# A change to a kernel

A Trainium2 kernel in Tile. Each change is traced through the code before it is run; then its result is given, and at the end why.

## The kernel

This version passes the check below. Parts that the changes do not touch are left out, as marked.

~~~python
import heapq
import itertools
import math
from collections import defaultdict, deque
from contextlib import ExitStack
import numpy as np
import concourse.bass as bass
import concourse.tile as tile
from concourse import mybir
from concourse.masks import make_identity
from concourse._compat import with_exitstack
F = mybir.dt.float32
I32 = mybir.dt.int32
AF = mybir.ActivationFunctionType
ALU = mybir.AluOpType
AX = mybir.AxisListType
PSUM = bass.MemoryType.PSUM
DRAM = bass.MemoryType.DRAM
P = 128
S = 256
D = 256
H = 16
DH = 16
FF = 1024
NE = 8
HID = 64
# ... lines 27 to 30 left out
PE, DVE, ACT, POOL, SP = "PE", "DVE", "ACT", "POOL", "SP"
DMA = "DMA"
DVE2 = "DVE2"
# ... lines 34 to 40 left out
BF = mybir.dt.bfloat16
# ... lines 42 to 150 left out
    assert all(p.done for p in parts)
# ... lines 152 to 181 left out
def network(ctx: ExitStack, tc: tile.TileContext, a: dict, out: bass.AP):
    nc = tc.nc
    T = out.shape[0]
    B = T // S
    NT = T // P
    CAP = -(-T // 4)
    NSL = NE * CAP
    CBLK = min(512, CAP)
    QT_ = CBLK // P
    cst = ctx.enter_context(tc.tile_pool(name="cst", bufs=1))
    dpool = ctx.enter_context(tc.tile_pool(name="dpool", bufs=1, space=DRAM))
    h2buf = dpool.tile([T, D], F, name="h2buf")
# ... lines 194 to 200 left out
    ident = cst.tile([P, P], F, name="ident")
    make_identity(nc, ident)
    ones = cst.tile([P, P], F, name="ones")
    nc.gpsimd.memset(ones, 1.0)
    negh = cst.tile([P, 1], F, name="negh")
    nc.gpsimd.memset(negh, -0.5)
    cols = cst.tile([P, N_COLS], F, name="cols")
    nc.sync.dma_start(cols, a["cols"])
    condT = cst.tile([P, B], F, name="condT")
    nc.sync.dma_start(condT, a["condT"])
    L_all = cst.tile([P, NT, NE], F, name="L_all")
    styc = cst.tile([P, 2, B], F, name="styc")
    demc = cst.tile([P, B, 2], F, name="demc")
# ... lines 214 to 221 left out
    def load_w(pool, name, n, rows=D, tag=None):
        k = rows // P
# ... lines 224 to 235 left out
    def normalize(o, x2, mv, rstd):
        for t in range(2):
            nc.vector.tensor_scalar(
                o[:, t, :], x2[:, t, :], mv[:, t, 0:1], rstd[:, t : t + 1], ALU.subtract, ALU.mult
# ... lines 240 to 254 left out
    def project(ps, xT, w, n0=0):
        for t in range(2):
            for c in range(2):
                nc.tensor.matmul(
                    ps[:, t, :], xT[:, c, t * P : (t + 1) * P], w[:, c, n0 : n0 + D],
# ... lines 260 to 266 left out
    def get(r, name, shape=None, dtype=F):
        pool, own, turns = rings[r]
        yield turns
        return pool.tile(shape or own, dtype, name=name, tag=r)
    def back(r):
        return "back", rings[r][2]
# ... lines 273 to 275 left out
        ps = yield from get("mm", "mm", TS)
# ... lines 277 to 308 left out
    def condition_tables(l, w, style, demod, d2, n, at=0.0):
        yield None, at
# ... lines 311 to 319 left out
        w2 = yield from get("sh", "w2")
        s2 = sm.tile([P, 2, B], F, name="s2", bufs=2)
        ps = yield from get("mm", "mm", [P, 2, B])
# ... lines 323 to 333 left out
        nc.vector.tensor_mul(w2, w, w)
        nc.vector.tensor_mul(s2, style, style)
        ps = yield from get("mm", "mm", [P, 2, B])
        yield PE, 1.8
        for m in range(2):
            for c in range(2):
                nc.tensor.matmul(
                    ps[:, m, :], w2[:, c, m * P : (m + 1) * P], s2[:, c, :], start=(c == 0), stop=(c == 1)
# ... lines 342 to 350 left out
    def demodulation(demod, d2, b0, b1, after=None, at=0.0):
        if after is not None:
            yield "join", after
            yield None, at
# ... lines 355 to 377 left out
    W3 = [P, NT, NE]
    SLAB = P // NE
    NSB = -(-NT // SLAB)
    AT1 = 8
    i8b = cst.tile([P, P, 2], BF, name="i8b")
    prow = cst.tile([P, 1], F, name="prow")
    none = cst.tile([P, 1], F, name="none")
    place = cst.tile([P, CAP // P], F, name="place")
    ttb = cst.tile([P, NT], BF, name="ttb")
    rev = cst.tile([P, NE], F, name="rev")
    utb = cst.tile([P, P], BF, name="utb")
    e8b = cst.tile([P, NE], BF, name="e8b")
    oneb = cst.tile([P, 1], BF, name="oneb")
    before = cst.tile([P, NSB, NT * NE], BF, name="before")
    def numbers():
        yield None, 300.0
        io = yield from get("sh", "io", [P, P, 2], I32)
# ... lines 395 to 399 left out
        nc.vector.tensor_scalar(rev, io[:, :NE, 0], -1.0, float(NE), ALU.mult, ALU.add)
        yield back("sh")
        io = yield from get("sh", "io", [P, 2, P], I32)
        yield POOL, 0.3
        nc.gpsimd.iota(io[:, 0, :NT], [[1, NT]], base=0, channel_multiplier=0)
        nc.gpsimd.iota(io[:, 1, :1], [[1, 1]], base=0, channel_multiplier=1)
        yield ACT, 0.5
        nc.scalar.copy(ttb, io[:, 0, :NT])
        nc.scalar.copy(prow, io[:, 1, :1])
        nc.scalar.activation(none, io[:, 1, :1], AF.Copy, bias=float(T))
        yield POOL, 1.0
        nc.gpsimd.memset(oneb, 1.0)
        nc.gpsimd.affine_select(
            utb, oneb.to_broadcast([P, P]), [[1, P]], ALU.is_ge, 0.0, base=0, channel_multiplier=-1
        )
        nc.gpsimd.iota(io[:, 0, :NE], [[-1, NE]], base=P, channel_multiplier=1)
        yield DVE, 0.4
        nc.vector.tensor_single_scalar(io[:, 0, :NE], io[:, 0, :NE], NE - 1, ALU.bitwise_and)
        nc.vector.tensor_scalar(e8b, io[:, 0, :NE], 0.0, None, ALU.is_equal)
        nc.gpsimd.iota(io[:, 1, : CAP // P], [[P, CAP // P]], base=0, channel_multiplier=1)
        yield ACT, 0.3
        nc.scalar.copy(place, io[:, 1, : CAP // P])
        yield back("sh")
        for n in range(NSB):
            yield POOL, 1.2
            nc.gpsimd.affine_select(
                before[:, n, :], e8b.unsqueeze(1).to_broadcast(W3),
                [[NE, NT], [1, NE]], ALU.is_gt, 0.0, base=-P * n, channel_multiplier=-1,
            )
    NHI = NSL // P
    LATE = 2 * min(4, B)
    firsts = cst.tile([P, 2, NT], F, name="firsts")
    nths = cst.tile([P, 2, NT], F, name="nths")
# ... lines 433 to 439 stand in the diff
        revb = rev.unsqueeze(1).to_broadcast(shape)
        lg = L_all[:, a:b, :]
        mk = [mbs[:, k, a * NE : b * NE].rearrange("p (t e) -> p t e", e=NE) for k in range(2)]
        for k in range(2):
            e3 = yield from get("sh", "e3", shape)
            if k == 1:
                l2 = yield from get("sh", "lg", shape)
                yield DVE2, 0.1 + W * 0.0095
# ... lines 448 to 450 left out
            def each(v):
                return v.unsqueeze(2).to_broadcast(shape)
            for n in range(5):
                yield DVE2 if n in (1, 2, 4) else DVE, 0.1 + W * 0.0095
                if n == 0:
                    nc.vector.tensor_reduce(top, lg, AX.X, ALU.max)
                elif n == 1:
                    nc.vector.tensor_tensor(e3, lg, each(top), ALU.is_equal)
                elif n == 2:
                    nc.vector.tensor_tensor(e3, e3, revb, ALU.mult)
                elif n == 3:
                    nc.vector.tensor_reduce(first, e3, AX.X, ALU.max)
                else:
                    nc.vector.tensor_tensor(mk[k], each(first), revb, ALU.is_equal)
            yield back("sh")
        yield back("sh")
    def places_of(a, b):
# ... lines 468 to 473 stand in the diff
            for n in range(n0, n1):
                nc.tensor.matmul(
                    cps[: wide[n], k, n : n + 1], mbs[:, k, n * P : n * P + wide[n]], oneb, start=True, stop=True
                )
        for n in range(n0, n1):
            yield DVE, 0.15
            nc.vector.tensor_copy(cntb[: wide[n], :, n], cps[: wide[n], :, n])
        yield back("mm")
        step = 2 if 2 * W * NE <= 512 else 1
# ... lines 483 to 495 stand in the diff
            nc.vector.tensor_tensor(e3, loc, mbs[:, k0 : k0 + step, a * NE : b * NE], ALU.mult)
            yield back("mm")
            yield DVE, 0.1 + step * W * 0.0095
            nc.vector.tensor_reduce(
                nths[:, k0 : k0 + step, a:b], e3.rearrange("p k (t e) -> p k t e", e=NE), AX.X, ALU.add
            )
            yield back("sh")
    def tokens_of(a, b, wide, into):
        W = b - a
        shape = [P, 2, 2, W]
        f = yield from get("sh", "hf", shape)
        i = yield from get("sh", "hi", shape, I32)
        hl = yield from get("sh", "hl", shape, BF)
# ... lines 509 to 515 stand in the diff
        nc.vector.tensor_single_scalar(i[:, 1], i[:, 0], P - 1, ALU.bitwise_and)
        nc.vector.tensor_single_scalar(i[:, 0], i[:, 0], 7, ALU.logical_shift_right)
# ... lines 518 to 532 stand in the diff
        def by_place(ol, oh, o1, k, t, w, before):
            yield ACT, 0.15 + 0.125 * w
            nc.scalar.activation(oh[:, :, 1, :, :], o1, AF.Copy, scale=prow)
            yield back("sh")
            if before is not None:
                yield "join", before
            yield from product(ol, oh, k, t, w)
        for k in range(2):
            for t in range(0, W, AT1):
                w = min(AT1, W - t)
                ol = yield from get("sh", "ol", [P, w // 2, P, 2], BF)
                o1 = yield from get("sh", "o1", [P, w // 2, NHI, 2], BF)
                oh = yield from get(wide, "oh", [P, w // 2, 2, NHI, 2], BF)
                def each(v, n):
                    return v.rearrange("p (g i) -> p g i", i=2).unsqueeze(2).to_broadcast([P, w // 2, n, 2])
                numbers_ = i8b.unsqueeze(1).to_broadcast([P, w // 2, P, 2])
                yield DVE2, 0.08 + 0.067 * w
                nc.vector.tensor_tensor(o1, numbers_[:, :, :NHI, :], each(hl[:, 0, k, t : t + w], NHI), ALU.is_equal)
                yield DVE2, 0.08 + 0.067 * w
                nc.vector.tensor_tensor(ol, numbers_, each(hl[:, 1, k, t : t + w], P), ALU.is_equal)
                yield DVE2, 0.08 + 0.067 * w
                nc.vector.tensor_tensor(oh[:, :, 0, :, :], o1, each(ttb[:, a + t : a + t + w], NHI), ALU.mult)
                last = Part(by_place(ol, oh, o1, k, t, w, last))
                yield last
        yield back("sh")
        yield "join", last
    def routed_early(sequences):
        for p in sequences[: B - LATE // 2]:
            yield "join", p
        for step in (choices_of, places_of):
# ... lines 563 to 570 stand in the diff
    def rowA(name):
        o, n = ROWS_A[name]
        return rowsA[:, o : o + n]
    def weight(name, n, k=2, p=P):
        return wA.tile([p, k, n], F, name="w_" + name)
    wqkv = {l: weight(f"wqkv{l}", 3 * D) for l in (1, 2)}
    wout = {l: weight(f"wo{l}", D) for l in (1, 2)}
    wg1, wdn, wr = weight("wg1", P), weight("wdn", HID), weight("wr", NE)
    wg2 = wA.tile([P, D], F, name="wg2")
# ... lines 580 to 586 left out
    def constants():
# ... lines 588 to 594 left out
        ps = yield from get("mm", "mm", [P, D])
# ... lines 596 to 606 left out
        nc.gpsimd.affine_select(hsel, ones[:, :8], [[-DH, 8]], ALU.is_ge, 0.0, base=0, channel_multiplier=1)
        nc.gpsimd.affine_select(hsel, hsel, [[DH, 8]], ALU.is_ge, 0.0, base=DH - 1, channel_multiplier=-1)
        yield DVE, 0.2
        nc.vector.tensor_reduce(evens, hsel.rearrange("p (i e) -> p e i", e=2), AX.X, ALU.add)
# ... lines 611 to 630 left out
    sm = pa.enter_context(tc.tile_pool(name="sm", bufs=8))
    vaug_turn = {1: Turns(1), 2: Turns(1)}
    answered = [Turns(0) for _ in range(B)]
    def windows(kk, j0, n):
        v = kk[:, :, j0 * DH : j0 * DH + D]
        return bass.AP(v.tensor, v.offset, [v.ap[0], v.ap[1], (DH, n), (1, D)])
    def head_softmax_attention(kk, o0, b, exact):
# ... lines 638 to 642 left out
        def weights(t, j0, n, t1=None):
            ts = slice(t, t + 1 if t1 is None else t1)
# ... lines 645 to 649 left out
            return bass.AP(v.tensor, v.offset + 9 * 0 + 8 + 8 * (j0 - 8), [v.ap[0], v.ap[1], (8, n), (9, H)])
        for j0 in range(0, 9, 4):
# ... lines 652 to 655 left out
            yield DVE2, 0.57 * n if w == D else 0.4
            nc.vector.tensor_tensor(
                pr, kk[:, :, :w].unsqueeze(2).to_broadcast([P, 2, n, w]), windows(kk, j0, n)[:, :, :, :w], ALU.mult
            )
            for t in range(2):
                yield DVE, 0.3 * n if w == D else 0.26
                nc.vector.tensor_reduce(
                    e[:, t, j0 : j0 + n, :] if exact
                    else e[:, t, 8 : 8 + w // DH, j0 : j0 + n].rearrange("p h j -> p j h"),
                    pr[:, t].rearrange("p j (h d) -> p j h d", d=DH), AX.X, ALU.add,
# ... lines 666 to 672 left out
        if exact:
# ... lines 674 to 677 left out
            nc.vector.tensor_reduce(mx, e.rearrange("p t j h -> p t h j"), AX.X, ALU.max)
            nc.vector.tensor_tensor(e, e, mx.unsqueeze(2).to_broadcast([P, 2, H, H]), ALU.subtract)
# ... lines 680 to 692 left out
        if exact:
            yield DVE, 1.5
            nc.vector.tensor_reduce(rs, e.rearrange("p t j h -> p t h j"), AX.X, ALU.add)
        else:
            rs2 = sm.tile([P, 2, H], F, name="rs2", bufs=3)
            yield DVE, 1.5
            nc.vector.tensor_reduce(rs, e[:, :, 8:, :8], AX.X, ALU.add)
            nc.vector.tensor_reduce(rs2, weights(0, 8, 8, 2).rearrange("p t j h -> p t h j"), AX.X, ALU.add)
# ... lines 701 to 703 left out
        def summed(t, one, two):
# ... lines 705 to 710 left out
            for n in (4, 2):
                yield DVE2, 0.1 + 0.27 * n
                nc.vector.tensor_tensor(one[:, :n], one[:, :n], one[:, n : 2 * n], ALU.add)
            yield DVE2, 0.8
            nc.vector.tensor_tensor(o0[:, t, :], one[:, 0], one[:, 1], ALU.add)
            o = o0[:, t, :].rearrange("p (h d) -> p h d", h=H)
            nc.vector.tensor_tensor(o, o, rs[:, t].unsqueeze(2).to_broadcast([P, H, DH]), ALU.mult)
            yield back("hp")
        if b < 2:
            acc = yield from get("mm", "mm", [P, 2, D])
            for t in range(2):
                for j0 in (0, 8):
                    pr = yield from get("hp", "hprod2")
                    yield DVE2, 2.3
                    nc.vector.tensor_tensor(
                        pr.rearrange("p j (h d) -> p j h d", d=DH),
                        weights(t, j0, 8)[:, 0].unsqueeze(3).to_broadcast([P, 8, H, DH]),
# ... lines 728 to 737 left out
                nc.vector.tensor_tensor(
                    o0[:, t, :].rearrange("p (h d) -> p h d", h=H), acc[:, t, :].rearrange("p (h d) -> p h d", h=H),
                    rs[:, t].unsqueeze(2).to_broadcast([P, H, DH]), ALU.mult,
# ... lines 741 to 744 left out
        for t in range(2):
            prs = []
            for j0 in (8, 0):
                pr = yield from get("hp", "hprod2")
                prs.append(pr)
                yield DVE2, 2.3
                nc.vector.tensor_tensor(
                    pr.rearrange("p j (h d) -> p j h d", d=DH),
                    weights(t, j0, 8)[:, 0].unsqueeze(3).to_broadcast([P, 8, H, DH]),
# ... lines 754 to 761 left out
    def cosine_queries_and_keys(hT, qT, kT):
        bqk = rowA("bqk1").rearrange("p (h d) -> p h d", d=DH)
        def normed(qk, n2):
# ... lines 765 to 767 left out
            yield DVE2, 0.7
            nc.vector.tensor_tensor(qk, qk, n2.unsqueeze(2).to_broadcast([P, 2 * H, DH]), ALU.mult)
        yield "stage", "queries by token"
        halves = []
        for t in range(2):
# ... lines 773 to 788 left out
            nc.vector.tensor_reduce(n2, sq, AX.X, ALU.add)
# ... lines 790 to 816 left out
        ps = yield from get("mm", "mm", TS)
# ... lines 818 to 827 left out
        ps = yield from get("mm", "mm", TS)
# ... lines 829 to 871 left out
        ps = yield from get("mm", "mm", TS)
# ... lines 873 to 877 left out
    def attention(l, hT, b, exact, beside=None):
# ... lines 879 to 893 left out
        if exact and l == 2:
            both = yield from get("hp", "both")
# ... lines 896 to 982 left out
        ps = yield from get("mm", "mm", TS)
# ... lines 984 to 1004 left out
    def adapter_weights(b, wd, wu):
        yield "stage", "adapter's weights"
        yield "join", adapter_part
        g1 = yield from get("sh", "dgbb", [P, 2 * HID])
        g2 = yield from get("sh", "ugbb", [P, 2 * D])
# ... lines 1010 to 1038 left out
    def add_bo2(c2):
        yield "stage", "bias"
        yield POOL, 1.3
        nc.gpsimd.tensor_tensor(c2, c2, rowA("bo2").unsqueeze(1).to_broadcast([P, 2, D]), ALU.add)
# ... lines 1043 to 1045 left out
    def sequence(b, exact):
# ... lines 1047 to 1058 left out
        ps = yield from get("mm", "mm", TS)
# ... lines 1060 to 1068 left out
        ps = yield from get("mm", "mm", [P, 2, D])
# ... lines 1070 to 1073 left out
        nc.scalar.copy(
            kk.rearrange("p t (r d) -> p t r d", r=2), ps.unsqueeze(2).to_broadcast([P, 2, 2, D])
# ... lines 1076 to 1085 left out
        ps = yield from get("mm", "mm", TS)
# ... lines 1087 to 1119 left out
        ps = yield from get("mm", "mm", [P, 2, D])
# ... lines 1121 to 1132 left out
        ps = yield from get("mm", "mm", TS)
# ... lines 1134 to 1146 left out
        ps = []
# ... lines 1148 to 1151 left out
        for t in range(2):
            r = slice(t * HID, (t + 1) * HID)
# ... lines 1154 to 1172 left out
        ps = yield from get("mm", "mm", [P, 2, D])
# ... lines 1174 to 1187 left out
        nc.sync.dma_start(h2buf[b * S : (b + 1) * S, :].rearrange("(t p) d -> p t d", p=P), xh)
        hT = yield from transposed(xh, "hT", scale=lambda c: col("ln2g", c), bias=lambda c: col("ln2b", c))
        yield back("sh")
        ps = yield from get("mm", "mm", [P, 2, NE])
# ... lines 1192 to 1213 left out
    again = wA.tile([1, 1], I32, name="again")
    def smallest(g, r):
# ... lines 1216 to 1219 left out
        nc.vector.tensor_scalar(okay, r, 1e-20, None, ALU.is_ge)
        yield DVE2, 0.5
        nc.vector.scalar_tensor_tensor(okay, r, 1e20, okay, ALU.is_le, ALU.mult)
        yield DVE, 0.4
        nc.vector.tensor_reduce(okmin[:, g : g + 1], okay, AX.XYZ, ALU.min)
        yield back("sh")
        yield back("sums")
    def moderate():
# ... lines 1228 to 1239 left out
        ps = yield from get("mm", "mm", [P, B // NR])
# ... lines 1241 to 1243 left out
        nc.vector.tensor_reduce(oksum, ps[0:1, :], AX.X, ALU.add)
# ... lines 1245 to 1259 left out
    wD = pb.enter_context(tc.tile_pool(name="wD", bufs=1))
# ... lines 1261 to 1265 left out
    sm = pb.enter_context(tc.tile_pool(name="smD", bufs=8))
    g12 = wD.tile([P, 2, NT], F, name="g12")
    gslot = wD.tile([P, NHI], F, name="gslot")
    grow = wD.tile([P, NHI], I32, name="grow")
    row = wD.tile([P, NHI], I32, name="row")
    tok = wD.tile([P, NHI], I32, name="tok")
    w_eff = wD.tile([P, 2, FF], F, name="w_eff")
    w_con = wD.tile([P, 8, D], F, name="w_con")
    b_eff = wD.tile([P, 8], F, name="b_eff")
    rowsD = wD.tile([P, N_ROWS_D], F, name="rowsD")
# ... lines 1276 to 1278 left out
    qacc = wD.tile([P, 2, 2 * 4 + 3], F, name="qacc")
    aphr = wD.tile([P, D], F, name="aphr")
    waq = {n: wD.tile([P, 2, D], F, name="wa_" + n) for n in ("aq", "ak")}
    abq = {n: wD.tile([P, 2], F, name="ab_" + n) for n in ("aq", "ak")}
    wphi, aphi = waq["aq"], abq["aq"]
    phs = wD.tile([P, 1], F, name="phs")
    bvec = wD.tile([P, 2, B], F, name="bvec")
    wcat = wD.tile([P, 8, D], F, name="wcat")
    bcon = wD.tile([P, D], F, name="bcon")
    ids = wD.tile([P, 3, NT], I32, name="ids")
    keep = 1.0 - 0.2
    def bc(v):
        return v.unsqueeze(2).to_broadcast(W3)
    def column(name, dtype=F):
        return wD.tile([P, NT], dtype, name=name)
    def column_h(name, dtype=F):
        return wD.tile([P, NHI], dtype, name=name)
# ... lines 1296 to 1302 stand in the diff
        counted = Part(ends())
# ... lines 1304 to 1348 stand in the diff
        nc.vector.tensor_copy(ti, to[:, 0])
        nc.vector.scalar_tensor_tensor(tq, to[:, 0], float(P), to[:, 1], ALU.mult, ALU.add)
        nc.vector.tensor_single_scalar(ti, ti, 1, ALU.bitwise_and)
        yield DVE, 1.0
        nc.vector.scalar_tensor_tensor(grow, late, float(T), tq, ALU.mult, ALU.add)
        nc.vector.tensor_copy(rf, ti)
        nc.vector.scalar_tensor_tensor(rf, rf, 1.0 - P, to[:, 1], ALU.mult, ALU.add)
        nc.vector.tensor_add(rf, rf, tq)
        nc.vector.scalar_tensor_tensor(rf, rf, none, used, ALU.subtract, ALU.mult)
        nc.vector.tensor_scalar(row, rf, none, None, ALU.add)
    def gates():
# ... lines 1360 to 1365 stand in the diff
        nc.scalar.activation(pr, pr, AF.Exp)
        yield DVE, 1.2
        nc.vector.tensor_reduce(sm_, pr, AX.X, ALU.add)
        nc.vector.reciprocal(sm_, sm_)
        yield DVE2, 0.7
        nc.vector.tensor_tensor(pr, pr, bc(sm_), ALU.mult)
# ... lines 1372 to 1385 stand in the diff
            yield DVE, 1.2
            nc.vector.tensor_reduce(g, e3, AX.X, ALU.add)
            nc.vector.scalar_tensor_tensor(g, s_, float(CAP), g, ALU.is_le, ALU.mult)
            gk.append(g)
        yield DVE, 1.4
        nc.vector.tensor_add(den, gk[0], gk[1])
        nc.vector.tensor_scalar_max(den, den, float(np.finfo(np.float32).eps))
        nc.vector.reciprocal(den, den)
        for k in range(2):
# ... lines 1395 to 1397 left out
        ps = yield from get("mm", "mm", [P, P])
        yield PE, 0.2
        nc.tensor.transpose(ps[: 2 * NT, :], g12.rearrange("p k t -> p (k t)"), ident)
        gT = yield from get("sh", "g12T", [P, P])
        yield DVE, 0.3
        nc.vector.tensor_copy(gT[: 2 * NT, :], ps[: 2 * NT, :])
        yield back("mm")
        yield SP, 0.1
        nc.sync.dma_start(gbuf.rearrange("(r p) o -> r (p o)", p=P), gT[: 2 * NT, :])
        yield back("sh")
    lanes_w, lanes_b = Turns(2), Turns(4)
    hid_turn = Turns(2)
# ... lines 1410 to 1415 stand in the diff
        yield POOL, 1.1 * QT_
        for j in range(j0, j0 + QT_):
            nc.gpsimd.indirect_dma_start(
                gslot[:, j : j + 1], None, gbuf[:, :], bass.IndirectOffsetOnAxis(ap=grow[:, j : j + 1], axis=0)
            )
        yield None, 2.0
    def add_to_tokens(y, j0, n):
        for t in range(n):
            yield scatter_turn
            yield POOL, 1.6
            nc.gpsimd.indirect_dma_start(
                rrows[:, :], bass.IndirectOffsetOnAxis(ap=row[:, j0 + t : j0 + t + 1], axis=0), y[:, t, :], None,
# ... lines 1428 to 1433 left out
    def behind_gathers(t):
        yield "join", gathered
        yield POOL, 0.15
        nc.gpsimd.memset(t, 0.0)
    def load_expert(e, w):
        yield lanes_w
        w["w1"] = yield from get("big", "w1", [P, 2, FF])
        w["w2"] = yield from get("big", "w2", [P, 8, D])
        w["b2"] = yield from get("sh", "b2", [P, D])
        if e == 1:
# ... lines 1444 to 1449 stand in the diff
        nc.sync.dma_start(w["b2"], a["b2"][e : e + 1, :].to_broadcast([P, D]))
        yield DMA, 10.5
# ... lines 1452 to 1458 stand in the diff
            x = yield from get("sh", "xg")
            xg += [x[:, 0, :], x[:, 1, :]]
        yield POOL, 1.1 * QT_
# ... lines 1462 to 1468 stand in the diff
        yield DMA, 2.6
        yield None, 2.0
        if e == 0 and blk > 0:
            yield "join", turned_first
        hT = []
        for c in range(2):
            ps = yield from get("mm", "mm", [P, QT_, P])
            yield PE, 0.55
            for t in range(QT_):
                nc.tensor.transpose(ps[:, t, :], xg[t][:, c * P : (c + 1) * P], ident)
            h = yield from get("sh", "ehT", [P, CBLK])
# ... lines 1480 to 1485 left out
        if e == 0 and blk == 0:
# ... lines 1487 to 1493 left out
        last = e == NE - 1 and blk == CAP // CBLK - 1 and QT_ % 2 == 0
        wide = QT_ // 2 if last else QT_
        hid = []
        def relu(f, ps, c0):
            bcol = cols[:, C_B1 + 8 * e + f : C_B1 + 8 * e + f + 1]
            o = hid[f // 4][:, f % 4, c0 : c0 + wide * P]
            engine = yield (ACT, 0.1 + 0.15 * wide), (DVE, 0.1 + 0.16 * wide)
# ... lines 1501 to 1505 left out
        for q0 in range(0, QT_, wide):
            c0 = q0 * P
            rs = []
            for f in range(8):
                if q0 == 0 and f % 4 == 0:
                    h = yield from get("big", "hid", [P, 4, CBLK])
                    hid.append(h)
                ps = yield from get("mm", "bh", [P, wide * P])
                yield PE, 0.465 * wide
                for c in range(2):
                    nc.tensor.matmul(
                        ps, w["w1"][:, c, f * P : (f + 1) * P], hT[c][:, c0 : c0 + wide * P], start=(c == 0), stop=(c == 1)
# ... lines 1518 to 1520 left out
            if q0 + wide == QT_:
# ... lines 1522 to 1526 left out
            for t0 in range(q0, q0 + wide, each):
                n = min(each, QT_ - t0)
                ps = yield from get("mm", "by", [P, 2, D])
                for t in range(n):
                    yield PE, 3.72
                    for f in range(8):
                        nc.tensor.matmul(
                            ps[:, t, :], hid[f // 4][:, f % 4, (t0 + t) * P : (t0 + t + 1) * P], w["w2"][:, f, :],
# ... lines 1535 to 1538 left out
                nc.vector.tensor_add(ysb[:, :n, :], ps[:, :n, :], w["b2"].unsqueeze(1).to_broadcast([P, n, D]))
# ... lines 1540 to 1553 left out
        if blk == CAP // CBLK - 1:
# ... lines 1555 to 1559 left out
    def butterfly_stage(x, w, s, transposed):
# ... lines 1561 to 1569 left out
        for o, i, y in ((u, w5[..., 0, 0], t[0]), (v, w5[..., 0, 1], t[1]), (u, w5[..., 1, 0], t[2])):
            yield DVE2, 1.1
            nc.vector.tensor_tensor(y, o, i, ALU.mult)
        yield DVE2, 0.7
        nc.vector.tensor_tensor(u, t[0], t[1], ALU.add)
        yield DVE2, 1.1
        nc.vector.tensor_tensor(v, v, w5[..., 1, 1], ALU.mult)
        yield DVE2, 0.7
# ... lines 1578 to 1580 left out
    def butterflies(after):
# ... lines 1582 to 1584 left out
        yield from behind_gathers(w_eff[:, 0, 0:1])
# ... lines 1586 to 1600 left out
        ps = yield from get("mm", "mm", [P, 8])
# ... lines 1602 to 1624 left out
        for p in first_parts[: NG + 2]:
# ... lines 1626 to 1638 left out
    cw = wD.tile([P, 2, D], F, name="cw")
    wq = {n: wD.tile([P, 2, D], F, name="wq_" + n) for n in ("aq", "ak")}
    wav = wD.tile([P, 2, D], F, name="wav")
    wD_iw2 = wD.tile([P, 2, D], F, name="w_iw2")
    def last_weights():
        yield from behind_gathers(cw[:, 0, 0:1])
# ... lines 1645 to 1650 left out
    NG = B - direct
    gram = []
    grams = itertools.count()
    def answer(b):
        for p in blocks:
# ... lines 1656 to 1670 left out
        ps = yield from get("mm", "mm", TS)
# ... lines 1672 to 1701 left out
        else:
            for q, n in enumerate(("aq", "ak")):
# ... lines 1704 to 1717 left out
    def squares():
        for p in first_parts[:NG]:
            yield "join", p
        g0 = yield from get("big", "g0", [P, D + 1])
        g1 = yield from get("big", "g1", [P, P + 1])
# ... lines 1723 to 1759 left out
    def phi_weights():
        blk = yield from get("sh", "blk", [P, 2, P])
# ... lines 1762 to 1810 left out
        ps = yield from get("mm", "mm", TS)
# ... lines 1812 to 1819 left out
        ps = yield from get("mm", "mm", TS)
# ... lines 1821 to 1836 left out
        ps = yield from get("mm", "mm", TS)
# ... lines 1838 to 1886 left out
        nc.vector.tensor_reduce(smax, awr, AX.X, ALU.max, negate=True)
# ... lines 1888 to 1896 left out
        for g, k0 in enumerate((0, 2, 10)):
# ... lines 1898 to 1906 left out
        ps = yield from get("mm", "mm", TS)
# ... lines 1908 to 1923 left out
    def norms(before):
# ... lines 1925 to 1929 left out
        ps = yield from get("mm", "mm", TS)
        yield PE, 0.3
        nc.tensor.matmul(ps[:, 0, 0:2], ones, qs, start=True, stop=True)
        tot = wD.tile([P, 2], F, name="tot")
        rn = wD.tile([P, 2], F, name="rn")
# ... lines 1935 to 1945 left out
    def norm_rows():
        yield "join", norm_part
# ... lines 1948 to 1950 left out
        ps = yield from get("mm", "mm", TS)
# ... lines 1952 to 1966 left out
    def tables(b, gt):
        for n, q in (("pw", 0), ("ct", 1), ("ms", 2)):
            for t in range(2):
                j = 2 * b + t
                yield POOL, 1.1
                nc.gpsimd.indirect_dma_start(
                    gt[n][:, t, :], None, a[n + "gb"][:, :],
                    bass.IndirectOffsetOnAxis(ap=ids[:, q, j : j + 1], axis=0),
# ... lines 1975 to 1999 left out
    def answer_out(b, begin, before):
# ... lines 2001 to 2003 left out
        if b < 2:
            yield from table_tiles(b, gt)
            yield "join", first_parts[-3]
# ... lines 2007 to 2014 left out
        yield None, 9.0 if b in (2, 3) else 2.0
        ps = yield from get("mm", "mm", [P, 2, D])
# ... lines 2017 to 2020 left out
        nc.vector.tensor_add(v, ps, rowD("bv").unsqueeze(1).to_broadcast([P, 2, D]))
        yield back("mm")
        for p in before:
            yield "join", p
        ph = yield from get("sh", "ph")
        ps = yield from get("mm", "mm", [P, 2, D])
# ... lines 2027 to 2029 left out
        yield "join", rows_part
        yield DVE, 0.7
        nc.vector.tensor_add(ph, ps, aphr.unsqueeze(1).to_broadcast([P, 2, D]))
# ... lines 2033 to 2035 left out
        s_ = sm.tile([P, 2, H], F, name="s_")
        rs = sm.tile([P, 2, H], F, name="rs_")
        yield DVE, 1.1
        nc.vector.tensor_reduce(
            s_.rearrange("p t h -> p (t h)"), ph.rearrange("p t (h m) -> p (t h) m", m=DH), AX.X, ALU.add
        )
        nc.vector.tensor_scalar_mul(s_, s_, phs)
        nc.vector.reciprocal(rs, s_)
# ... lines 2044 to 2046 left out
        for f in (s_, rs):
            yield DVE, 0.7
            nc.vector.tensor_tensor(vh, vh, f.rearrange("p t h -> p (t h)").unsqueeze(2).to_broadcast(SB), ALU.mult)
# ... lines 2050 to 2061 left out
        late = b < 3
        pt = Part(side_part(xh, gt, "ct", 2, "t", cT, DVE if late else POOL))
        ps_ = Part(side_part(xh, gt, "ms", 0, "s", cT, DVE if late else POOL))
        if not late:
# ... lines 2066 to 2068 left out
        if late:
# ... lines 2070 to 2074 left out
        ps = yield from get("mm", "mm", TS)
# ... lines 2076 to 2090 left out
        ps = yield from get("mm", "mm", TS)
        for m in range(2):
            yield PE, 3.5
            for i, (n, k0) in enumerate((("x", 6), ("t", 2), ("s", 4), ("h", 0))):
                for c in range(2):
                    nc.tensor.matmul(
                        ps[:, m, :], wcat[:, k0 + c, m * P : (m + 1) * P], cT[n][:, c, :],
# ... lines 2098 to 2106 left out
        ps = yield from get("mm", "mm", [P, 2, D])
# ... lines 2108 to 2112 left out
        nc.vector.tensor_add(u, ps, rowD("intb2").unsqueeze(1).to_broadcast([P, 2, D]))
# ... lines 2114 to 2116 left out
        ps = yield from get("mm", "mm", TS)
# ... lines 2118 to 2133 left out
        yield "join", matrices
# ... lines 2135 to 2155 left out
        nc.gpsimd.tensor_tensor(x3, x3, bcon.unsqueeze(1).to_broadcast([P, 2, D]), ALU.add)
        for p in gs:
            yield "join", p
        ps = yield from get("mm", "do", [P, 2, D])
# ... lines 2160 to 2175 left out
    routed = Part(routing())
    loads, blocks = [], []
    for e in range(NE):
        w = {}
        loads.append(Part(load_expert(e, w)))
        for blk in range(CAP // CBLK):
            blocks.append(Part(expert_block(e, blk, w, loads[-1], routed)))
    lanes_c, lanes_d = Turns(6), Turns(4)
    weights_part = Part(last_weights())
    matrices = Part(butterflies([]))
    table_part = Part(small_tables())
    first_parts = [Part(answer(b)) for b in range(B)]
    square_part = Part(squares() if NG > 0 else iter(()))
    norm_part = Part(norms([*first_parts, square_part, table_part]))
    rows_part = Part(norm_rows())
# ... lines 2191 to 2197 stand in the diff
    pb.close()
def _layout(i):
    x = np.asarray(i["x"])
    B = x.shape[0]
    T = B * S
    g = {k: np.asarray(v) for k, v in i.items()}
    cc = np.ascontiguousarray
    a = {}
    a["x"] = cc(x.reshape(T, D))
# ... lines 2207 to 2211 left out
    a["ids"] = cc(np.stack(ids, axis=1))
# ... lines 2213 to 2230 left out
    cols.append(g["L0_ffn_b1"].reshape(8 * NE, P).T)
# ... lines 2232 to 2240 left out
    a["cols"] = cc(np.concatenate(cols, axis=1))
# ... lines 2242 to 2256 left out
    a["wqkv1"] = cc(
        np.concatenate([placed(g["L0_attn_Wq"].T), placed(g["L0_attn_Wk"].T), g["L0_attn_Wv"].T], axis=1)
    )
    a["wqkv2"] = cc(np.concatenate([placed(g["L0_ffn_wq"]), placed(g["L0_ffn_wk"]), g["L0_ffn_wv"]], axis=1))
# ... lines 2261 to 2263 left out
    a["wg2"] = cc(np.repeat(g["L0_attn_Wg2"].T, DH, axis=1)[:, turned])
    a["wdn"] = cc(g["L0_cond2_down_project"])
    a["wup"] = cc(g["L0_cond2_up_project"])
    a["dgb"] = cc(np.concatenate([g["L0_cond2_down_gamma"], g["L0_cond2_down_beta"]], axis=1))
    a["ugb"] = cc(np.concatenate([g["L0_cond2_up_gamma"], g["L0_cond2_up_beta"]], axis=1))
    a["wr"] = cc(g["L0_ffn_wr"])
    a["w1"] = cc(g["L0_ffn_w1"])
    a["w2"] = cc(g["L0_ffn_w2"])
# ... lines 2272 to 2277 left out
    blk = np.zeros((D, P), np.float32)
    for h in range(H):
        blk[h * DH : (h + 1) * DH, (h % 8) * DH : (h % 8 + 1) * DH] = g["L1_attn_weights"][h].T
    a["ablk"] = blk
    a["pwgb"] = cc(np.concatenate([g["L1_cond2_pw_g"], g["L1_cond2_pw_b"]], axis=1))
    a["ctgb"] = cc(
        np.concatenate([g["L1_cond2_cp_g"], g["L1_cond2_cp_b"], g["L1_cond2_tm_g"], g["L1_cond2_tm_b"]], axis=1)
    )
    a["msgb"] = cc(np.concatenate([g["L1_cond2_ms_g"], g["L1_cond2_ms_b"]], axis=1))
# ... lines 2287 to 2297 left out
def kernel(**inputs):
# ... lines 2299 to 2306 left out
    B = given["condT"].shape[1]
# ... lines 2308 to 2312 left out
~~~

## The check

Each version is built for the chip and then run in the instruction-level simulator with its race detector on. The run must end, and the outputs must be finite and agree with the reference within bounds. A version can fail by a data race, a semaphore race, a deadlock, NaN or inf, wrong values, a read of memory that it has not written, or a refusal by the build. The simulator fills memory that was never written with NaN and refuses most reads of bytes that still belong to an earlier tile. Tile gives a tile its slot at its first write; tiles of one tag take their slots in the order in which the code first writes them, while other ready work may be reordered; a deadlock over slots is found when the kernel is built.

## Change 1, to the kernel above

~~~diff
--- before.py
+++ after.py
@@ -433,7 +433,8 @@
     tops = cst.tile([P, 2, NT], F, name="tops")
     mbs = cst.tile([P, 2, NT * NE], BF, name="mbs")
     cntb = cst.tile([P, 2, NSB], BF, name="cntb")
-    early = cst.tile([P, 2, 2 * NHI], F, name="early")
+    early = cst.tile([P, 2, NHI], F, name="early")
+    etok = cst.tile([P, NHI], I32, name="etok")
     def choices_of(a, b):
         W = b - a
         shape = [P, W, NE]
@@ -468,6 +469,7 @@
         W = b - a
         n0, n1 = a // SLAB, -(-b // SLAB)
         wide = [(min(b, (n + 1) * SLAB) - n * SLAB) * NE for n in range(n1)]
+        rows = [slice(max(0, a - n * SLAB) * NE, wide[n]) for n in range(n1)]
         cps = yield from get("mm", "cnt", [P, 2, NSB])
         yield PE, 0.07 * 2 * (n1 - n0)
         for k in range(2):
@@ -483,13 +485,20 @@
         for k0 in range(0, 2, step):
             shape = [P, step, W * NE]
             loc = yield from get("mm", "loc", shape)
-            yield PE, (1 + n1) * step * (0.05 + W * 0.0065)
+            yield PE, (1 + n1 - n0) * step * 1.5 * (0.05 + W * 0.0065)
             for i in range(step):
                 nc.tensor.matmul(loc[:, i, :], utb, mbs[:, k0 + i, a * NE : b * NE], start=True, stop=False)
-                for n in range(n1):
+                for n in range(n0, n1):
+                    r = rows[n]
+                    w = r.stop - r.start
+                    if k0 + i == 1:
+                        nc.tensor.matmul(
+                            loc[:, i, :].rearrange("p (t e) -> p t e", e=NE), cntb[r, 0, n : n + 1].to_broadcast([w, P]),
+                            e8b[r].unsqueeze(1).to_broadcast([w, W, NE]), start=False, stop=False,
+                        )
                     nc.tensor.matmul(
-                        loc[:, i, :], cntb[: wide[n], k0 + i, n : n + 1].to_broadcast([wide[n], P]),
-                        before[: wide[n], n, a * NE : b * NE], start=False, stop=(n == n1 - 1),
+                        loc[:, i, :], cntb[r, k0 + i, n : n + 1].to_broadcast([w, P]),
+                        before[r, n, a * NE : b * NE], start=False, stop=(n == n1 - 1),
                     )
             e3 = yield from get("sh", "e3", shape)
             yield DVE, 0.1 + step * W * 0.0095
@@ -509,7 +518,8 @@
         nth = nths[:, :, a:b]
         yield DVE, 1.3
         nc.vector.tensor_scalar(f[:, 0], nth, float(CAP), float(2 * NSL), ALU.is_gt, ALU.mult)
-        for k, (op, at) in enumerate(((ALU.add, NE * CAP - 1), (ALU.subtract, (NE + 1) * CAP))):
+        op, at = (ALU.add, NE * CAP - 1) if a == 0 else (ALU.subtract, (NE + 1) * CAP)
+        for k in range(2):
             nc.vector.scalar_tensor_tensor(f[:, 1, k], firsts[:, k, a:b], -float(CAP), nth[:, k], ALU.mult, op)
             nc.vector.scalar_tensor_tensor(i[:, 0, k], f[:, 1, k], float(at), f[:, 0, k], ALU.add, ALU.add)
         yield DVE, 0.8
@@ -518,15 +528,16 @@
         nc.vector.tensor_copy(hl, i)
         yield back("sh")
         yield back("sh")
-        tps = yield from get("mm", "tps", [P, 2, 2 * NHI])
+        tps = yield from get("mm", "tps", [P, 2, NHI])
         into.append(tps)
         last = None
         def product(ol, oh, k, t, w):
             yield PE, 0.135 * w
             for i in range(w):
                 nc.tensor.matmul(
-                    tps[:, k, :], ol[:, i // 2, :, i % 2], oh[:, i // 2, :, :, i % 2].rearrange("p a h -> p (a h)"),
-                    start=(t + i == 0), stop=(t + i == W - 1),
+                    tps.rearrange("p a h -> p (a h)"), ol[:, i // 2, :, i % 2],
+                    oh[:, i // 2, :, :, i % 2].rearrange("p a h -> p (a h)"),
+                    start=(k == 0 and t + i == 0), stop=(k == 1 and t + i == W - 1),
                 )
             yield back("sh")
             yield back(wide)
@@ -563,8 +574,9 @@
             yield from step(0, NT - LATE)
         got = []
         yield from tokens_of(0, NT - LATE, "kk", got)
-        yield DVE, 0.8
+        yield DVE, 0.6
         nc.vector.tensor_copy(early, got[0])
+        nc.vector.scalar_tensor_tensor(etok, early[:, 0], float(P), early[:, 1], ALU.mult, ALU.add)
         yield back("mm")
     rowsA = wA.tile([P, N_ROWS_A], F, name="rowsA")
     nc.scalar.dma_start(rowsA, a["rows_a"].to_broadcast([P, N_ROWS_A]))
@@ -1296,7 +1308,8 @@
     rest = []
     late = column_h("late")
     used = column_h("used")
-    cc = wD.tile([P, 2, NE], F, name="cc")
+    of_early, of_late = column_h("of_early"), column_h("of_late")
+    cc = wD.tile([P, 2, 2, NE], F, name="cc")
     def routing():
         yield from choices_of(NT - LATE, NT)
         yield from places_of(NT - LATE, NT)
@@ -1304,45 +1317,68 @@
         yield counted
         got = []
         yield from tokens_of(NT - LATE, NT, "big", got)
-        both = yield from get("sh", "both", [P, 2, 2, NHI])
         to = wD.tile([P, 2, NHI], F, name="to")
         yield "join", counted
-        yield DVE, 0.75
-        nc.vector.tensor_add(both.rearrange("p k a h -> p k (a h)"), got[0], early)
+        yield DVE, 0.4
+        nc.vector.tensor_tensor(to, got[0], of_late.unsqueeze(1).to_broadcast([P, 2, NHI]), ALU.mult)
         yield back("mm")
         yield DVE2, 1.0
-        nc.vector.tensor_tensor(to, both[:, 1], late.unsqueeze(1).to_broadcast([P, 2, NHI]), ALU.mult)
-        nc.vector.tensor_add(to, to, both[:, 0])
+        nc.vector.tensor_tensor(early, early, of_early.unsqueeze(1).to_broadcast([P, 2, NHI]), ALU.mult)
+        nc.vector.tensor_add(to, to, early)
         yield DVE, 0.3
         nc.vector.scalar_tensor_tensor(tok, to[:, 0], float(P), to[:, 1], ALU.mult, ALU.add)
-        yield back("sh")
         rest.append(Part(gates()))
         yield rest[-1]
         rest.append(Part(slots(to)))
         yield rest[-1]
     def ends():
-        ps = yield from get("mm", "mm", [P, 2, NE])
-        yield PE, 0.5
-        for k in range(2):
-            for n in range(NSB):
-                w = min(SLAB, NT - n * SLAB) * NE
-                nc.tensor.matmul(
-                    ps[:, k, :], cntb[:w, k, n : n + 1].to_broadcast([w, P]), e8b[:w],
-                    start=(n == 0), stop=(n == NSB - 1),
-                )
+        ps = yield from get("mm", "mm", [P, 2, 2, NE])
+        yield PE, 0.6
+        border = NT - LATE
+        for c, (a, b) in enumerate(((0, border), (border, NT))):
+            n0, n1 = a // SLAB, -(-b // SLAB)
+            for k in range(2):
+                for n in range(n0, n1):
+                    r = slice(max(0, a - n * SLAB) * NE, (min(b, (n + 1) * SLAB) - n * SLAB) * NE)
+                    nc.tensor.matmul(
+                        ps[:, c, k, :], cntb[r, k, n : n + 1].to_broadcast([r.stop - r.start, P]), e8b[r],
+                        start=(n == n0), stop=(n == n1 - 1),
+                    )
         yield DVE, 0.15
         nc.vector.tensor_copy(cc, ps)
         yield back("mm")
-        from_ = wD.tile([P, NE], F, name="from_")
+        all_ = wD.tile([P, 2, NE], F, name="all_")
+        ends_ = wD.tile([P, 4, NE], F, name="ends_")
+        first_end, early_end, late_start, second_end = (ends_[:, i] for i in range(4))
+        room = wD.tile([P, NE], F, name="room")
+        kept = wD.tile([P, 2, NE], F, name="kept")
         E3 = [P, NE, CAP // P]
-        yield DVE, 1.0
-        nc.vector.tensor_scalar(from_, cc[:, 1, :], -1.0, float(CAP), ALU.mult, ALU.add)
-        for o, v in ((late, cc[:, 0, :]), (used, from_)):
+        def reached(v):
+            m = wD.tile([P, NHI], F, name="reached")
             nc.vector.tensor_tensor(
-                o.rearrange("p (e h) -> p e h", e=NE), place.unsqueeze(1).to_broadcast(E3),
+                m.rearrange("p (e h) -> p e h", e=NE), place.unsqueeze(1).to_broadcast(E3),
                 v.unsqueeze(2).to_broadcast(E3), ALU.is_ge,
             )
-        nc.vector.scalar_tensor_tensor(used, late, 0.0, used, ALU.is_equal, ALU.max)
+            return m
+        yield DVE, 1.8
+        nc.vector.tensor_add(all_, cc[:, 0], cc[:, 1])
+        nc.vector.tensor_scalar(room, all_[:, 0], float(CAP), -1.0, ALU.min, ALU.mult)
+        nc.vector.tensor_scalar(room, room, float(CAP), None, ALU.add)
+        nc.vector.tensor_scalar(first_end, cc[:, 0, 0], float(CAP), None, ALU.min)
+        nc.vector.tensor_tensor(kept[:, 0], cc[:, 0, 1], room, ALU.min)
+        nc.vector.tensor_tensor(kept[:, 1], all_[:, 1], room, ALU.min)
+        nc.vector.tensor_add(early_end, first_end, kept[:, 0])
+        nc.vector.tensor_add(second_end, first_end, room)
+        nc.vector.tensor_add(late_start, early_end, room)
+        nc.vector.tensor_tensor(late_start, late_start, kept[:, 1], ALU.subtract)
+        yield DVE, 1.9
+        g1, g2, g3, g4 = [reached(ends_[:, i]) for i in range(4)]
+        nc.vector.tensor_copy(of_late, g3)
+        nc.vector.tensor_scalar(of_early, g2, -1.0, 1.0, ALU.mult, ALU.add)
+        nc.vector.tensor_add(used, of_early, of_late)
+        nc.vector.tensor_tensor(late, g1, g2, ALU.subtract)
+        nc.vector.tensor_add(late, late, g3)
+        nc.vector.tensor_tensor(late, late, g4, ALU.subtract)
     def slots(to):
         ti, tq, rf = column_h("ti", I32), column_h("tq"), column_h("rf")
         yield DVE, 0.9
@@ -1360,6 +1396,7 @@
         pr = yield from get("sh", "pr", W3)
         e3 = yield from get("sh", "e3", W3)
         sm_, den = column("sm_"), column("den")
+        both = wD.tile([P, NE], F, name="both")
         yield DVE2, 0.7
         nc.vector.tensor_tensor(pr, L_all, bc(tops[:, 0, :]), ALU.subtract)
         yield ACT, 2.0
@@ -1372,14 +1409,24 @@
         gk = []
         for k in range(2):
             m = mbs[:, k, :].rearrange("p (t e) -> p t e", e=NE)
-            s_ = nths[:, k, :]
-            if k == 1:
-                s_ = column("s1")
-                yield DVE2, 0.7
-                nc.vector.tensor_tensor(e3, m, cc[:, 0, :].unsqueeze(1).to_broadcast(W3), ALU.mult)
-                yield DVE, 0.9
-                nc.vector.tensor_reduce(s_, e3, AX.X, ALU.add)
-                nc.vector.tensor_add(s_, s_, nths[:, k, :])
+            s_ = column(f"s{k}")
+            yield DVE2, 0.8
+            border = NT - LATE
+            if k == 0:
+                nc.vector.memset(e3[:, :border], 0.0)
+                o = cc[:, 0, 0, :]
+            else:
+                nc.vector.tensor_tensor(
+                    e3[:, :border], m[:, :border], cc[:, 1, 0, :].unsqueeze(1).to_broadcast([P, border, NE]), ALU.mult
+                )
+                nc.vector.tensor_add(both, cc[:, 0, 0], cc[:, 0, 1])
+                o = both
+            nc.vector.tensor_tensor(
+                e3[:, border:], m[:, border:], o.unsqueeze(1).to_broadcast([P, LATE, NE]), ALU.mult
+            )
+            yield DVE, 0.9
+            nc.vector.tensor_reduce(s_, e3, AX.X, ALU.add)
+            nc.vector.tensor_add(s_, s_, nths[:, k, :])
             g = column(f"g{k}")
             yield DVE2, 0.7
             nc.vector.tensor_tensor(e3, pr, m, ALU.mult)
@@ -1410,6 +1457,7 @@
     scatter_turn = Turns(1)
     scatters = []
     def slot_gates(j0):
+        yield "join", routed
         for p in rest:
             yield "join", p
         yield None, 2.0
@@ -1444,6 +1492,8 @@
             yield from behind_gathers(w["w1"][:, 0, 0:1])
         yield SP, 0.1
         nc.sync.dma_start(w["w1"], a["w1"][e].rearrange("(c p) f -> p c f", p=P))
+        if e == 0:
+            yield from behind_gathers(w["w2"][:, 0, 0:1])
         yield SP, 0.1
         nc.sync.dma_start(w["w2"], a["w2"][e].rearrange("(f p) d -> p f d", p=P))
         yield SP, 0.1
@@ -1452,7 +1502,9 @@
         yield None, 2.0
     def expert_block(e, blk, w, loaded, routed):
         yield lanes_b
-        yield "join", routed
+        ahead = blk < (CAP - LATE * P) // CBLK
+        if not ahead:
+            yield "join", routed
         s0 = e * CAP + blk * CBLK
         xg = []
         for t in range(0, QT_, 2):
@@ -1462,7 +1514,7 @@
         for t in range(QT_):
             j = s0 // P + t
             nc.gpsimd.indirect_dma_start(
-                xg[t], None, h2buf[:, :], bass.IndirectOffsetOnAxis(ap=tok[:, j : j + 1], axis=0)
+                xg[t], None, h2buf[:, :], bass.IndirectOffsetOnAxis(ap=(etok if ahead else tok)[:, j : j + 1], axis=0)
             )
         if e == 0 and blk == 0:
             yield gathered
@@ -2191,7 +2243,7 @@
     norm = {}
     with tc.manual_schedule():
         side_by_side(
-            [routed, loads[0], blocks[0], loads[1], matrices, *blocks[1:], weights_part, *loads[2:], table_part, *first_parts, square_part, norm_part, rows_part]
+            [loads[0], blocks[0], blocks[1], routed, loads[1], matrices, *blocks[2:], weights_part, *loads[2:], table_part, *first_parts, square_part, norm_part, rows_part]
             + [Part(answer_out(b, first_parts[-10] if b < 2 else norm_part, [norm_part])) for b in range(B)],
             LAGS_D,
         )
~~~

### Trace

**Step 1. Hunks in order.**
- `early` shrinks to `[P, 2, NHI]`; `etok` (I32) is new in `cst`.
- `places_of`: row slices `rows`, slabs `n0..n1` only, and an extra matmul into `loc` when `k0 + i == 1`.
- `tokens_of`: one slot formula for both choices; `tps` is `[P, 2, NHI]`, one accumulation group across `k`.
- `routed_early`: computes `etok`.
- `routing`, `ends`: masks `of_early`, `of_late`; `cc` is `[P, 2, 2, NE]`; new `wD` tiles `all_`, `ends_`, `room`, `kept`, and `reached`.
- `gates`: ranks rebuilt with `cc` and `both`; columns `s0`, `s1`.
- `slot_gates`: joins `routed`. `load_expert`: a second `behind_gathers` for `e == 0`. `expert_block`: `ahead` blocks use `etok` and skip the join.
- The part list is reordered.

**Step 2. Sizes.** B is not printed as a number, but `first_parts[-10]` asks for at least 10. With B = 32: T = 8192, NT = 64, CAP = 2048, NHI = 128, LATE = 8, border = 56, SLAB = 16, NSB = 4, CBLK = 512. With B = 16: NT = 32, CAP = 1024, NHI = 64, border = 24, NSB = 2. Both are tried below.

**Step 3. Are the matmul operands in `places_of` legal and complete?** For B = 32 early, a = 0 and b = 56: slabs 0..3, `wide = [128, 128, 128, 64]`, `rows[3] = 0:64`. Late, a = 56: n0 = 3, `rows[3] = 64:128`. Both operands start at partition 64 with 64 rows, and the output starts at 0. B = 16 late gives n0 = 1 and 64:128 again. `cntb` rows up to `wide[n]` are written just above by `tensor_copy(cntb[: wide[n], :, n], ...)`. The extra matmul streams `e8b` over W*NE = 448 columns at most, within 512. It follows the `start=True` utb matmul over exactly those columns, and the last `before` matmul stops the group. With step 2, group i = 0 is complete before i = 1 clears the bank's bits, so no partial sum is lost.

**Step 4. Do the slot numbers make sense?** `rev` is NE - e. Early: -CAP*(NE-e) + nth + NE*CAP - 1 = e*CAP + nth - 1. Late: e*CAP + CAP - nth. Early seconds carry the early firsts through the extra matmul, so they lie above them; late ones fill downward the same way. Within one half two tokens never share a slot. Early ranks above CAP get 2*NSL, giving a high part of at least 2*NHI, which no number below NHI matches.

**Step 5. Is the joined `tps` group in order?** `start=(k == 0 and t + i == 0)` needs the k = 0, t = 0 product first. Each `by_place` joins `before`, and `last` is carried across the k loop, set to None once only. The chain closes it. The tile is 1 KiB per partition for NHI = 128, one bank. All columns are covered by the flattened output.

**Step 6. Do the four boundaries agree with capacity?** Take e0 = 600, l0 = 300, e1 = 900, l1 = 500, CAP = 2048. room = 1148, first_end = 600, kept = 900 and 1148, early_end = 1500, second_end = 1748, late_start = 1500 + 1148 - 1148 = 1500. Late firsts take 1748..2047, kept late seconds (248) take 1500..1747. Correct. For e0 + l0 above CAP, room = 0 and late_start = first_end = early_end, also right. `late = g1 - g2 + g3 - g4` marks exactly the second choices.

**Step 7. Gate ranks.** k = 0: early adds 0, late adds early firsts. k = 1: early adds late firsts, late adds early firsts plus early seconds. With the partial counts in `nths` these restore the global ranks. `e3[:, :border]` is written in both branches, so the reduce reads no unwritten bytes.

**Step 8. Tiles of `reached`.** Lines:
`m = wD.tile([P, NHI], F, name="reached")`
`g1, g2, g3, g4 = [reached(ends_[:, i]) for i in range(4)]`
The pool is `tc.tile_pool(name="wD", bufs=1)`. No `tag` and no `bufs` is given to this tile, and name and variable are the same on each call. Does anything make the four tiles distinct? Other helpers on this pool vary the name: `column(f"g{k}")`, `"wa_" + n`, `"wq_" + n`. Tiles meant to repeat elsewhere carry more buffers, such as `sm.tile(..., name="rs2", bufs=3)`. Here all four share one tag with one slot.

**Step 9. Follow the slot.** Call 0 writes g1 into the only slot. Call 1's `tensor_tensor(m...)` is g2's first write and needs g1 released. g1's release depends on its last reader, `nc.vector.tensor_tensor(late, g1, g2, ALU.subtract)`. That reader also reads g2, so it must come after g2's write. Hence g2's write waits for the subtraction and the subtraction waits for g2's write. g2 similarly blocks g3 through `of_early`, and g3 blocks g4 through `of_late`. Reordering cannot help, because the cycle runs through data. It does not depend on B, and `ends` is always run by `counted = Part(ends())`.

**Step 10. Could this show up as something else?** A stale tile read would need the slot to be handed over before g1's readers, which slot allocation does not do; the release waits for all accessors. Space is not short in this respect: one slot of NHI*4 = 512 bytes is requested.

**Step 11. Remaining places.** Ahead blocks for B = 32: blk < (2048 - 1024)//512 = 2, slots 0..1023. At most 1024 late tokens choose an expert, so late slots are 1024 and up; `etok` is sufficient there. `etok` is written by `routed_early` before phase D reads it; unused entries are token 0, in range. For B = 16 no block is ahead. `slot_gates` joining `routed` ensures that `rest` is filled. Loads[0] now waits for `gathered`, yielded by the first block after its gathers; the ring depth of "big" is in left-out lines and cannot be settled here.

**Step 12. Weighing.** The arithmetic of the new layout holds. The certain fault is the single slot of `reached` with four tiles alive together, a cycle that should be found while the kernel is built, before any value is produced. The reordered parts are a smaller, open risk of the same kind. The forecast is a slot deadlock.

Verdict before the run: it deadlocks (chance of passing: 4 in 100).

### Result

The version deadlocked.

~~~text
DeadlockException: Deadlock detected!
Tile reached_33307 (needed by I-33308, InstTensorTensor from kernel.py::1358) is waiting for a slot of tag 'reached' (without tag= or offset=, a tile's tag is its name) of pool 'wD' (bufs=1); all of that tag's slots are held by reached_33305.
Tile bh_33408 (needed by I-33414, InstMatmult from kernel.py::1568) is waiting for a slot of tag 'mm' of pool 'r_mm' (bufs=8); all of that tag's slots are held by bh_33218, bh_33337, bh_33357, bh_33369, bh_33376, bh_33397, bh_33404, tps_33248.
If the tiles on a line above must be live at the same time, raise bufs= for their tag or give some of them another tag.
  line 2361, in kernel: with tile.TileContext(nc) as tc:
~~~

## Trying a fix

Steps 8 and 9 found this fault: `reached_33307`, needed by the `InstTensorTensor` I-33308, waits for the single slot that `reached_33305` holds in `wD`. The four masks need separate storage; the four output columns already offer it without taking more SBUF.

~~~diff
--- before.py
+++ after.py
@@ -1354,11 +1354,9 @@
         kept = wD.tile([P, 2, NE], F, name="kept")
         E3 = [P, NE, CAP // P]
-        def reached(v):
-            m = wD.tile([P, NHI], F, name="reached")
+        def reached(m, v):
             nc.vector.tensor_tensor(
                 m.rearrange("p (e h) -> p e h", e=NE), place.unsqueeze(1).to_broadcast(E3),
                 v.unsqueeze(2).to_broadcast(E3), ALU.is_ge,
             )
-            return m
         yield DVE, 1.8
         nc.vector.tensor_add(all_, cc[:, 0], cc[:, 1])
@@ -1373,11 +1371,11 @@
         nc.vector.tensor_tensor(late_start, late_start, kept[:, 1], ALU.subtract)
         yield DVE, 1.9
-        g1, g2, g3, g4 = [reached(ends_[:, i]) for i in range(4)]
-        nc.vector.tensor_copy(of_late, g3)
-        nc.vector.tensor_scalar(of_early, g2, -1.0, 1.0, ALU.mult, ALU.add)
+        for i, m in enumerate((late, of_early, of_late, used)):
+            reached(m, ends_[:, i])
+        nc.vector.tensor_tensor(late, late, of_early, ALU.subtract)
+        nc.vector.tensor_add(late, late, of_late)
+        nc.vector.tensor_tensor(late, late, used, ALU.subtract)
+        nc.vector.tensor_scalar(of_early, of_early, -1.0, 1.0, ALU.mult, ALU.add)
         nc.vector.tensor_add(used, of_early, of_late)
-        nc.vector.tensor_tensor(late, g1, g2, ALU.subtract)
-        nc.vector.tensor_add(late, late, g3)
-        nc.vector.tensor_tensor(late, late, g4, ALU.subtract)
     def slots(to):
         ti, tq, rf = column_h("ti", I32), column_h("tq"), column_h("rf")
~~~

The masks go into `late`, `of_early`, `of_late` and `used`, four tiles with their own tags, so no mask waits for another's slot. `late` is finished before `of_early` and `used` are overwritten, which keeps the arithmetic. SBUF use falls by one column. The second line, the full `mm` ring, is probably a consequence of DVE being stuck; a separate cycle there, or among the reordered loads, is the main remaining risk. Chance of passing: 78 in 100.

The patched version failed with a data race.

~~~text
PsumBankConflict: PSUM bank conflict (core 0): PE WRITE(mm_33221) and the earlier PE WRITE(mm_33221) both use PSUM bank 2, partitions 0-31, and nothing orders them: the earlier instruction is PE instruction #6985 and engine PE is only synchronized with PE instructions through #6955. PSUM collision: two Tensor Engine matmuls from different row tiles (stationary operands at SBUF partitions 0 and 64, tiling mode 64x128) write the same PSUM bank quadrant (partitions 0-127 and 0-127) without ordering. The PE array runs different row tiles of one tiling mode concurrently; on trn2 this is NRT error 1004 (PSUM_COLLISION) at 4 or more fp32 columns per matmul and silently wrong sums at 1-2 columns. Order the two with a semaphore wait, or put them on different banks. (neuron-cc's scheduler fences such pairs, in a pass concourse does not run; Tile serializes the accesses to each PSUM bank.)
[cut]
~~~

### A second try, on top of the first

The first fault is gone: the kernel builds and runs, and a fault it hid now shows. The message, cut at its end, names two unordered PE writes to `mm_33221` in bank 2, with stationary operands at SBUF partitions 0 and 64, mode 64x128. That fits only `ends`. With B = 32, the early half ends on `cntb[0:64]` of slab 3; the late half starts there on `cntb[64:128]`. Change 1's `ps[:, c, k, :]` puts both in one bank, and Tile leaves two TensorE writes there to queue order. As the message puts it, separate banks for the halves or a wait between them would cure this. One `mm` tile per half, copied and given back before the next is requested, supplies either and holds one slot at a time. In `places_of`, no `loc` tile mixes 0:64 with 64:128.

~~~diff
--- before.py
+++ after.py
@@ -1333,19 +1333,19 @@
         yield rest[-1]
     def ends():
-        ps = yield from get("mm", "mm", [P, 2, 2, NE])
-        yield PE, 0.6
         border = NT - LATE
         for c, (a, b) in enumerate(((0, border), (border, NT))):
             n0, n1 = a // SLAB, -(-b // SLAB)
+            ps = yield from get("mm", "mm", [P, 2, NE])
+            yield PE, 0.3
             for k in range(2):
                 for n in range(n0, n1):
                     r = slice(max(0, a - n * SLAB) * NE, (min(b, (n + 1) * SLAB) - n * SLAB) * NE)
                     nc.tensor.matmul(
-                        ps[:, c, k, :], cntb[r, k, n : n + 1].to_broadcast([r.stop - r.start, P]), e8b[r],
+                        ps[:, k, :], cntb[r, k, n : n + 1].to_broadcast([r.stop - r.start, P]), e8b[r],
                         start=(n == n0), stop=(n == n1 - 1),
                     )
-        yield DVE, 0.15
-        nc.vector.tensor_copy(cc, ps)
-        yield back("mm")
+            yield DVE, 0.15
+            nc.vector.tensor_copy(cc[:, c], ps)
+            yield back("mm")
         all_ = wD.tile([P, 2, NE], F, name="all_")
         ends_ = wD.tile([P, 4, NE], F, name="ends_")
~~~

Each half writes its own PSUM tile. Two live tiles never share a bank, and if the slot is reused its first write waits for the DVE copy, so the 0:64 and 64:128 row tiles are separated. Both copies together fill `cc`. Holding one `mm` slot at a time adds no hold-and-wait. The extra turn shifts the emission order, and a later race or wrong value may still be hidden. Chance of passing: 82 in 100.

The patched version passed the check.

The pass confirms both repairs within the check; the patched version was not run on a chip. It cures both faults: the masks have separate storage, and the halves no longer write different row tiles into one live bank. It gives up one joint copy for two and takes a second `mm` turn. "That fits only `ends`" rests partly on left-out lines, since `slice(t * HID, (t + 1) * HID)` also starts rows at 0 and 64.

## Why change 1 failed

The deciding rule, printed in the first message, is that a tile without `tag=` or `offset=` takes its name as its tag. Before the change the lines were safe because `ends` wrote its two masks straight into `late` and `used`. With those masks repaired, the `mm` ring no longer blocked, so its line was a consequence.

The second rule, on the Trainium skill's page "PSUM — Partial Sum Buffer", is that different row tiles may not write one PSUM bank at the same time. Queue order between TensorE instructions does not prevent that. `ends` was safe before because `cntb[:w, k, n : n + 1]` always started at partition 0; the split at `border` brought in a start at partition 64.

On a chip. The build stops while the instructions are being ordered, so no program exists and nothing reaches a chip.

The trace in hindsight. Steps 8 and 9 decided the deadlock: one name, one slot, and a subtraction that needs `g1` and `g2` together.

Step 9 is false in "g2 similarly blocks g3 through `of_early`, and g3 blocks g4 through `of_late`" if that is read as a cycle through data. `of_early` reads only `g2`, `of_late` reads only `g3`, and the subtraction `g1` minus `g2`, which writes `late`, does not need `g3`. The data cycle is the `g1`/`g2` pair alone.

Step 3 checked the row slices in `places_of` but never took up those in `ends`, where the early half ends on rows `0:64` and the late half uses `64:128` of the same slab. The first try's run exposed that pair once the deadlock was gone.

Step 11 left the reordered parts and the second `behind_gathers` open, on left-out lines. Neither try touches them and the patched version passed, so they hide no fault that the check finds.

To carry over. When a change adds a helper that allocates a tile under a fixed name in a `bufs=1` pool, count the calls whose results are live together, and look for an instruction that reads one of them and also needs a later one, directly or through other results. When it slices matmul operands by partition, list the start partitions of all matmuls that write one PSUM bank.
